# A change to a kernel

A Trainium2 kernel in Tile for eight cores. Each change is traced through the code before it is run; then its result is given, and at the end why.

## The inputs

From the reference program:

~~~python
kernel_name = 'mk_adj_preln_d4_adj_64_1af81e'
~~~

The reference program's inputs, by name, type and shape, before any split over the cores:

~~~text
x: bfloat16 [4096, 64]
adj: bfloat16 [4096, 4096]
L0_gnn_r: bfloat16 [1]
L0_gnn_w_att: bfloat16 [128, 1]
L0_gnn_b_att: bfloat16 [1]
L1_gnn_W: bfloat16 [128, 64]
L1_gnn_b: bfloat16 [64]
L2_gnn_W: bfloat16 [2, 128, 64]
L3_gnn_weight: bfloat16 [64, 64]
L3_gnn_bias: bfloat16 [64]
~~~

## The kernel

This version passes the check below.

~~~python
import contextlib
import concourse.bass as bass
from concourse import mybir
from concourse.masks import make_identity
F32 = mybir.dt.float32
BF = mybir.dt.bfloat16
I16 = mybir.dt.int16
ALU = mybir.AluOpType
AF = mybir.ActivationFunctionType
AX = mybir.AxisListType.X
GROUPS = [list(range(8))]
K = 84
BIG = 1.0e9
TMAX = 0.9999998807907104
ATMAX2 = 16.635532333438686
YMIN = 1.0e-7
FLOOR = 5.0e-8
DSC = 2.0 ** -40
LDSC = 13.862943611198906
def input_shard_spec():
    rows = (("core_a", "core_b", "hbm"), None)
    return {"adj": rows, "x": rows}
def kernel(tc, ins, outs):
    nc = tc.nc
    x, adj = ins["x"], ins["adj"]
    out = outs[0]
    V, A, G, PE = nc.vector, nc.scalar, nc.gpsimd, nc.tensor
    def load_table(set_id):
        A.add_instruction(mybir.InstLoadActFuncSet(
            name=nc.get_next_instruction_name(), engine=mybir.EngineType.Activation,
            ins=[], outs=[], act_func_set_id=set_id))
    with tc.sbuf_pool(name="cst", bufs=1) as cst, tc.sbuf_pool(name="wrk", bufs=2) as wrk, \
            contextlib.ExitStack() as es, \
            tc.manual_schedule(engines={mybir.EngineType.Activation, mybir.EngineType.PE}):
        stp = es.enter_context(tc.sbuf_pool(name="stp", bufs=1))
        def ct(shape, dt, name):
            return cst.tile(shape, dt, name=name)
        def bc(ap, n=4, d=64):
            return ap.unsqueeze(2).broadcast_to([128, n, d])
        xo = ct([128, 4, 64], BF, "xo")
        nc.sync.dma_start(out=xo[:], in_=x.rearrange("(s p) d -> p s d", p=128))
        rb = ct([128, 1], BF, "rb")
        nc.scalar.dma_start(out=rb[:], in_=ins["L0_gnn_r"][:].partition_broadcast(128))
        wat = ct([128, 128], BF, "wat")
        nc.scalar.dma_start(out=wat[:], in_=ins["L0_gnn_w_att"][:, 0].partition_broadcast(128))
        bb = ct([128, 1], BF, "bb")
        nc.sync.dma_start(out=bb[:], in_=ins["L0_gnn_b_att"][:].partition_broadcast(128))
        load_table(6)
        idn = ct([128, 128], BF, "idn")
        make_identity(nc, idn[:])
        epsv = ct([128, 1], F32, "epsv")
        V.memset(epsv[:], 1e-5)
        lnb = ct([128, 1], F32, "lnb")
        V.memset(lnb[:], 1.0e-30)
        yb = ct([128, 1], F32, "yb")
        V.memset(yb[:], -LDSC)
        def s4(name):
            return ct([128, 4], F32, name)
        def s1(name):
            return ct([128, 1], F32, name)
        rf = s1("rf")
        V.tensor_copy(out=rf[:], in_=rb[:])
        bf = s1("bf")
        V.tensor_copy(out=bf[:], in_=bb[:])
        c = s1("c")
        V.tensor_tensor(out=c[:], in0=rf[:], in1=rf[:], op=ALU.mult)
        V.reciprocal(out=c[:], in_=c[:])
        nc_ = s1("nc_")
        V.tensor_scalar(out=nc_[:], in0=c[:], scalar1=-1.0, scalar2=None, op0=ALU.mult)
        c2 = s1("c2")
        V.tensor_scalar(out=c2[:], in0=c[:], scalar1=2.0, scalar2=None, op0=ALU.mult)
        rabs = s1("rabs")
        V.scalar_tensor_tensor(out=rabs[:], in0=rf[:], scalar=-1.0, in1=rf[:], op0=ALU.mult, op1=ALU.max)
        sc = s1("sc")
        V.reciprocal(out=sc[:], in_=rabs[:])
        lsc = s1("lsc")
        A.activation(out=lsc[:], in_=sc[:], func=AF.Ln)
        nlsc = s1("nlsc")
        V.tensor_scalar(out=nlsc[:], in0=lsc[:], scalar1=-1.0, scalar2=None, op0=ALU.mult)
        lmx = s1("lmx")
        V.tensor_scalar(out=lmx[:], in0=rabs[:], scalar1=1.0 - 0.004, scalar2=None, op0=ALU.mult)
        A.activation(out=lmx[:], in_=lmx[:], func=AF.Ln)
        JT = ct([128, 8, 512], BF, "JT")
        V.memset(JT[:], 0.0)
        IT = ct([128, 4, 512], BF, "IT")
        V.memset(IT[:], 0.0)
        jn = stp.tile([128, 4, K], BF, name="jn")
        G.memset(jn[:], 0.0)
        G.memset(jn[:, :, 76:79], 1.0)
        gn32 = ct([128, 4, 34], F32, "gn")
        G.memset(gn32[:], 0.0)
        gn = gn32[:].bitcast(BF)
        IN = stp.tile([128, 4, 4, K], BF, name="IN")
        G.memset(IN[:], 0.0)
        G.memset(IN[:, 3, :, 81:84], 1.0)
        sm = s4("sm")
        V.tensor_reduce(out=sm[:], in_=xo[:], axis=AX, op=ALU.add)
        V.tensor_scalar(out=sm[:], in0=sm[:], scalar1=-1.0 / 64, scalar2=None, op0=ALU.mult)
        xc = stp.tile([128, 4, 64], F32, name="xc")
        V.tensor_tensor(out=xc[:], in0=xo[:], in1=bc(sm[:]), op=ALU.add)
        sq = stp.tile([128, 4, 64], F32, name="sq")
        V.tensor_tensor(out=sq[:], in0=xc[:], in1=xc[:], op=ALU.mult)
        s2 = s4("s2")
        V.tensor_reduce(out=s2[:], in_=sq[:], axis=AX, op=ALU.add)
        A.activation(out=s2[:], in_=s2[:], func=AF.Ln, scale=1.0 / 64, bias=epsv[:])
        rstd = s4("rstd")
        A.activation(out=rstd[:], in_=s2[:], func=AF.Exp, scale=-0.5)
        h = gn[:, :, 0:64]
        V.scalar_tensor_tensor(out=h, in0=xc[:], scalar=0.0, in1=bc(rstd[:]), op0=ALU.max, op1=ALU.mult)
        V.tensor_tensor(out=sq[:], in0=h, in1=h, op=ALU.mult)
        ybb = ct([128, 4, 3], F32, "ybb")
        y2 = ybb[:, :, 0]
        V.tensor_reduce(out=ybb[:, :, 0:1], in_=sq[:], axis=AX, op=ALU.add)
        G.tensor_copy(out=jn[:, :, 0:64], in_=h)
        ly = s4("ly")
        V.tensor_scalar(out=ly[:], in0=y2, scalar1=1e-15, scalar2=None, op0=ALU.max)
        A.activation(out=ly[:], in_=ly[:], func=AF.Ln)
        nn = s4("nn")
        A.activation(out=nn[:], in_=ly[:], func=AF.Exp, scale=0.5)
        tau = s4("tau")
        A.activation(out=tau[:], in_=ly[:], func=AF.Exp, scale=-0.5)
        bj = s4("bj")
        V.tensor_scalar(out=bj[:], in0=y2, scalar1=nc_[:], scalar2=1.0, op0=ALU.mult, op1=ALU.add)
        sgn = ct([128, 4, 2], F32, "sgn")
        pos, neg = sgn[:, :, 0], sgn[:, :, 1]
        V.tensor_scalar(out=pos, in0=bj[:], scalar1=0.0, scalar2=None, op0=ALU.is_ge)
        V.tensor_scalar(out=neg, in0=bj[:], scalar1=0.0, scalar2=None, op0=ALU.is_lt)
        babs = s4("babs")
        V.scalar_tensor_tensor(out=babs[:], in0=bj[:], scalar=-1.0, in1=bj[:], op0=ALU.mult, op1=ALU.max)
        V.tensor_scalar(out=babs[:], in0=babs[:], scalar1=FLOOR, scalar2=None, op0=ALU.max)
        V.tensor_scalar(out=nn[:], in0=nn[:], scalar1=sc[:], scalar2=TMAX, op0=ALU.mult, op1=ALU.min)
        lp = s4("lp")
        A.activation(out=lp[:], in_=nn[:], func=AF.Ln, bias=1.0)
        lm = s4("lm")
        A.activation(out=lm[:], in_=nn[:], func=AF.Ln, scale=-1.0, bias=1.0)
        load_table(2)
        rbabs = gn32[:, :, 33]
        V.reciprocal(out=rbabs, in_=babs[:])
        g1 = s4("g1")
        V.tensor_scalar(out=g1[:], in0=y2, scalar1=c[:], scalar2=1.0, op0=ALU.mult, op1=ALU.add)
        V.tensor_copy(out=gn[:, :, 64], in_=g1[:])
        V.tensor_tensor(out=gn[:, :, 65], in0=g1[:], in1=gn[:, :, 64], op=ALU.subtract)
        pr = stp.tile([128, 2, 4, 64], BF, name="pr")
        lr = ct([128, 2, 4], F32, "lr")
        for a in range(2):
            V.tensor_tensor(out=pr[:, a], in0=h, in1=wat[:, 64 * a:64 * a + 64].unsqueeze(1).broadcast_to([128, 4, 64]), op=ALU.mult)
        V.tensor_reduce(out=lr[:], in_=pr[:], axis=AX, op=ALU.add)
        V.tensor_tensor(out=ybb[:, :, 1:3], in0=sgn[:], in1=bc(babs[:], 4, 2), op=ALU.mult)
        def split3(E, src, dst, cols, n, tag):
            a, m, l = cols
            r = ct([128, 4, n], F32, "sp" + tag)
            E.tensor_copy(out=dst[:, :, a:a + n], in_=src)
            E.tensor_tensor(out=r[:], in0=src, in1=dst[:, :, a:a + n], op=ALU.subtract)
            E.tensor_copy(out=dst[:, :, m:m + n], in_=r[:])
            E.tensor_tensor(out=dst[:, :, l:l + n], in0=r[:], in1=dst[:, :, m:m + n], op=ALU.subtract)
        split3(V, ybb[:], jn, (64, 67, 70), 3, "y")
        V.tensor_copy(out=jn[:, :, 73:75], in_=jn[:, :, 64:65].broadcast_to([128, 4, 2]))
        V.tensor_copy(out=jn[:, :, 75:76], in_=jn[:, :, 67:68])
        V.tensor_copy(out=jn[:, :, 79:81], in_=sgn[:])
        V.tensor_tensor(out=lp[:], in0=lp[:], in1=lm[:], op=ALU.subtract)
        V.tensor_scalar(out=lp[:], in0=lp[:], scalar1=rabs[:], scalar2=0.5, op0=ALU.mult, op1=ALU.mult)
        V.tensor_tensor(out=tau[:], in0=tau[:], in1=lp[:], op=ALU.mult)
        V.tensor_tensor(out=lr[:], in0=lr[:], in1=tau[:].unsqueeze(1).broadcast_to([128, 2, 4]), op=ALU.mult)
        split3(V, lr[:, 1, :].unsqueeze(2), jn, (81, 82, 83), 1, "r")
        jt = stp.tile([K, 512], BF, name="jt")
        GN32 = ct([128, 8, 4, 34], F32, "GN")
        GN = GN32[:].bitcast(BF)
        adjT = ct([128, 32, 512], BF, "adjT")
        with tc.psum_pool(name="pst", bufs=1) as pst:
            pt = pst.tile([K, 4, 128], BF, name="pt")
            for s in range(4):
                PE.transpose(pt[:, s, :], jn[:, s, :], idn[:])
            V.tensor_copy(out=jt[:], in_=pt[:].rearrange("p a b -> p (a b)"))
            with tc.collective(replica_groups=GROUPS, shared_outs=[GN32[:], JT[0:K]], sems=2) as cc:
                rg, ra = cc.sems
                cc.remote_dma_broadcast_einops(GN32[:].rearrange("p r s f -> p r (s f)"), gn32[:].rearrange("p s f -> p (s f)"),
                                               remote_sem=rg, repeat="R p f -> S p R f")
                cc.remote_dma_broadcast_einops(JT[0:K], jt[:], remote_sem=ra, repeat="R p f -> S p R f")
                cc.wait_inc(rg, 16, acquire=[GN32[:]])
                cc.wait_inc(ra, 16, acquire=[JT[0:K]])
            G.tensor_tensor(out=jt[0:1, 0:8], in0=GN[0:1, :, 0, 0], in1=JT[0:1, :, 0], op=ALU.add)
            G.tensor_copy(out=gn[0:1, 0, 0:1], in_=jn[0:1, 0, 0:1])
            G.tensor_tensor(out=adjT[0:1, 0:32:4, 0], in0=jt[0:1, 0:8], in1=gn[0:1, 0, 0:1].broadcast_to([1, 8]), op=ALU.add)
            for q in range(8):
                nc.sync.dma_start_transpose(out=adjT[:, 4 * q:4 * q + 4, :], in_=adj[:, 512 * q:512 * q + 512])
            lown = s4("lown")
            V.tensor_scalar(out=lown[:], in0=lr[:, 0, :], scalar1=bf[:], scalar2=None, op0=ALU.add)
            split3(V, lown[:].unsqueeze(2), IN[:, 3, :, :], (76, 77, 78), 1, "l")
            kap = s4("kap")
            V.tensor_scalar(out=kap[:], in0=rbabs, scalar1=c[:], scalar2=None, op0=ALU.mult)
            km2 = s4("km2")
            V.tensor_scalar(out=km2[:], in0=kap[:], scalar1=-2.0, scalar2=None, op0=ALU.mult)
            hs = stp.tile([128, 4, 64], F32, name="hs")
            V.tensor_tensor(out=hs[:], in0=jn[:, :, 0:64], in1=bc(km2[:]), op=ALU.mult)
            V.tensor_copy(out=IN[:, 0, :, 0:64], in_=hs[:])
            V.tensor_tensor(out=IN[:, 1, :, 0:64], in0=hs[:], in1=IN[:, 0, :, 0:64], op=ALU.subtract)
            split3(V, kap[:].unsqueeze(2), IN[:, 0, :, :], (64, 73, 74), 1, "k")
            V.tensor_copy(out=IN[:, 0, :, 67:68], in_=IN[:, 0, :, 64:65])
            V.tensor_copy(out=IN[:, 0, :, 70:71], in_=IN[:, 0, :, 64:65])
            V.tensor_copy(out=IN[:, 0, :, 75:76], in_=IN[:, 0, :, 73:74])
            kx = s4("kx")
            V.tensor_tensor(out=kx[:], in0=kap[:], in1=y2, op=ALU.mult)
            split3(V, kx[:].unsqueeze(2), IN[:, 0, :, :], (76, 77, 78), 1, "x")
            V.tensor_scalar(out=IN[:, 0, :, 65:72:3], in0=neg.unsqueeze(2).broadcast_to([128, 4, 3]), scalar1=-1.0, scalar2=None, op0=ALU.mult)
            V.tensor_scalar(out=IN[:, 0, :, 66:73:3], in0=pos.unsqueeze(2).broadcast_to([128, 4, 3]), scalar1=-1.0, scalar2=None, op0=ALU.mult)
            V.tensor_scalar(out=IN[:, 2, :, 79], in0=neg, scalar1=BIG, scalar2=None, op0=ALU.mult)
            V.tensor_scalar(out=IN[:, 2, :, 80], in0=pos, scalar1=BIG, scalar2=None, op0=ALU.mult)
            for q in (3, 0, 1, 2):
                pi = pst.tile([K, 4, 128], BF, name="pi%d" % q)
                for s in range(4):
                    PE.transpose(pi[:, s, :], IN[:, q, s, :], idn[:])
                A.activation(out=IT[0:K, q, :], in_=pi[:].rearrange("p a b -> p (a b)"), func=AF.Copy)
        idn2 = ct([128, 128], BF, "idn2")
        G.tensor_scalar(out=idn2[:], in0=idn[:], scalar1=2.0, scalar2=None, op0=ALU.mult)
        onec = ct([128, 1], BF, "onec")
        G.memset(onec[:], 1.0)
        tri = ct([128, 128], BF, "tri")
        car = ct([128, 32], BF, "car")
        wbias = ct([128, 1], F32, "wbias")
        G.memset(wbias[:], 12800.0 - 32768.0)
        G.memset(tri[:], 0.0)
        G.affine_select(out=tri[:], in_=tri[:], compare_op=ALU.is_ge, fill=-128.0, base=0, pattern=[[1, 128]], channel_multiplier=-1)
        G.affine_select(out=tri[:], in_=tri[:], compare_op=ALU.not_equal, fill=32768.0, base=0, pattern=[[1, 128]], channel_multiplier=-1)
        G.memset(car[:], 0.0)
        G.affine_select(out=car[0:32, :], in_=car[0:32, :], compare_op=ALU.is_ge, fill=-128.0, base=0, pattern=[[1, 32]], channel_multiplier=-1)
        w1 = ct([64, 2, 64], BF, "w1")
        nc.scalar.dma_start(out=w1[:], in_=ins["L1_gnn_W"].rearrange("(a d) f -> d a f", a=2))
        w2 = ct([64, 2, 2, 64], BF, "w2")
        nc.scalar.dma_start(out=w2[:], in_=ins["L2_gnn_W"].rearrange("h (a d) f -> d h a f", a=2))
        w3 = ct([64, 64], BF, "w3")
        nc.scalar.dma_start(out=w3[:], in_=ins["L3_gnn_weight"][:, :])
        b1b = ct([128, 64], BF, "b1b")
        nc.scalar.dma_start(out=b1b[:], in_=ins["L1_gnn_b"][:].partition_broadcast(128))
        b3b = ct([128, 64], BF, "b3b")
        nc.scalar.dma_start(out=b3b[:], in_=ins["L3_gnn_bias"][:].partition_broadcast(128))
        es.close()
        lat = es.enter_context(tc.sbuf_pool(name="lat", bufs=1))
        bpool = lat
        B = lat.tile([128, 32, 512], BF, name="B")
        blk_es = contextlib.ExitStack()
        blk = blk_es.enter_context(tc.sbuf_pool(name="blk", bufs=3))
        blw = blk_es.enter_context(tc.sbuf_pool(name="blw", bufs=8))
        v = ct([128, 4, 66], F32, "v")
        NQ = 16
        AHEAD = 8
        with tc.manual_schedule(engines={mybir.EngineType.DVE, mybir.EngineType.Pool}), \
                tc.psum_pool(name="psu", bufs=3) as psu, tc.psum_pool(name="psz", bufs=2) as psz, \
                tc.psum_pool(name="psv", bufs=1) as psv:
            va = psv.tile([128, 4, 128], F32, name="va")
            st = [dict() for _ in range(NQ)]
            def rs_of(q, u):
                t = 2 * q + u
                return t // 4, t % 4
            def jts(q, u):
                r, s = rs_of(q, u)
                return JT[:, r, 128 * s:128 * s + 128]
            def rbs(q, u):
                r, s = rs_of(q, u)
                return GN32[:, r, s, 33:34]
            def Bq(q):
                return B[:, 2 * q:2 * q + 2, :].rearrange("p a b -> p (a b)")
            def sigma(q):
                px = psz.tile([128, 2, 512], F32, name="pz")
                for u in range(2):
                    PE.matmul(px[:, u, :], jts(q, u), IT[:, 3, :], start=True, stop=True)
                A.activation(out=Bq(q), in_=px[:].rearrange("p a b -> p (a b)"), func=AF.Sigmoid)
            def mask(q):
                G.tensor_tensor(out=Bq(q), in0=Bq(q), in1=adjT[:, 2 * q:2 * q + 2, :].rearrange("p a b -> p (a b)"), op=ALU.mult)
            def dist(q, act, pool):
                wb = blw.tile([128, 1024], BF, name="wb")
                D = blw.tile([128, 1024], BF, name="D")
                for u in range(2):
                    pu = psu.tile([128, 512], F32, name="pu")
                    PE.matmul(pu[:], jts(q, u), IT[:, 0, :], start=True, stop=False)
                    PE.matmul(pu[:], jts(q, u), IT[:, 1, :], start=False, stop=True)
                    sl = slice(512 * u, 512 * u + 512)
                    if act and u == 1:
                        A.activation(out=wb[:, sl], in_=pu[:], func=AF.Abs, scale=rbs(q, u))
                    else:
                        V.tensor_scalar(out=wb[:, sl], in0=pu[:], scalar1=rbs(q, u), scalar2=YMIN, op0=ALU.mult, op1=ALU.max)
                V.tensor_scalar(out=D[:], in0=wb[:], scalar1=1.0, scalar2=None, op0=ALU.add)
                (G if pool else V).tensor_tensor(out=D[:], in0=D[:], in1=wb[:], op=ALU.mult)
                st[q].update(wb=wb, D=D)
            def rootd(q):
                lD = blk.tile([128, 1024], F32, name="lD", bufs=2)
                A.activation(out=lD[:], in_=st[q]["D"][:], func=AF.Ln, scale=DSC, bias=lnb[:])
                Y = blk.tile([128, 1024], BF, name="Y")
                A.activation(out=Y[:], in_=lD[:], func=AF.Exp, scale=-0.5, bias=yb[:])
                st[q]["Y"] = Y
            def zsum(q):
                P = st[q]["D"]
                V.tensor_tensor(out=P[:], in0=P[:], in1=st[q]["Y"][:], op=ALU.mult)
                pz = psz.tile([128, 2, 512], F32, name="pz")
                wb = st[q]["wb"]
                for u in range(2):
                    PE.matmul(pz[:, u, :], idn2[:], wb[:, 512 * u:512 * u + 512], start=True, stop=False)
                    PE.matmul(pz[:, u, :], jts(q, u), IT[:, 2, :], start=False, stop=False)
                for u in range(2):
                    PE.matmul(pz[:, u, :], idn2[:], P[:, 512 * u:512 * u + 512], start=False, stop=True)
                st[q]["pz"] = pz
            def logz(q):
                Lg = blk.tile([128, 1024], BF, name="Lg")
                A.activation(out=Lg[:], in_=st[q]["pz"][:].rearrange("p a b -> p (a b)"), func=AF.Ln, bias=1.0)
                st[q]["Lg"] = Lg
            def weigh(q):
                Lg, Y = st[q]["Lg"], st[q]["Y"]
                for u in range(2):
                    sl = slice(512 * u, 512 * u + 512)
                    V.tensor_scalar(out=Lg[:, sl], in0=Lg[:, sl], scalar1=ATMAX2, scalar2=rbs(q, u), op0=ALU.min, op1=ALU.mult)
                V.tensor_tensor(out=Lg[:], in0=Lg[:], in1=Y[:], op=ALU.mult)
                V.tensor_tensor(out=Lg[:], in0=Lg[:], in1=Bq(q), op=ALU.mult)
            def agg(q):
                W = st[q]["Lg"]
                for u in range(2):
                    t = 2 * q + u
                    for s in range(4):
                        PE.matmul(va[:, s, 0:66], W[:, 512 * u + 128 * s:512 * u + 128 * s + 128], GN[:, t // 4, t % 4, 0:66],
                                  start=(t == 0 and s == 0), stop=(t == 31), skip_group_check=True)
            def nonzero(q):
                V.tensor_scalar(out=Bq(q), in0=adjT[:, 2 * q:2 * q + 2, :].rearrange("p a b -> p (a b)"), scalar1=0.0, scalar2=None, op0=ALU.not_equal)
            def count(q):
                for u in range(2):
                    t = 2 * q + u
                    for s in range(4):
                        PE.matmul(va[:, s, 66 + t:67 + t], B[:, t, 128 * s:128 * s + 128], onec[:], start=False, stop=True, skip_group_check=True)
            MA = 12
            for q in range(NQ):
                sigma(q)
                if q < AHEAD:
                    dist(q, False, False)
                if q < MA:
                    mask(q)
            load_table(6)
            for k in range(NQ + 5):
                if k < NQ:
                    rootd(k)
                if 0 <= k - 1 < NQ:
                    zsum(k - 1)
                if 0 <= k - 2 < NQ:
                    logz(k - 2)
                if AHEAD <= k - 1 + AHEAD < NQ:
                    dist(k - 1 + AHEAD, True, True)
                if k % 2 == 1 and MA + k // 2 < NQ:
                    mask(MA + k // 2)
                if 0 <= k - 2 < NQ:
                    weigh(k - 2)
                if 0 <= k - 3 < NQ:
                    agg(k - 3)
                    nonzero(k - 3)
                if 0 <= k - 5 < NQ:
                    count(k - 5)
            V.tensor_copy(out=v[:], in_=va[:, :, 0:66])
            cnt = ct([128, 4, 32], BF, "cnt")
            V.tensor_copy(out=cnt[:], in_=va[:, :, 66:98])
        blk_es.close()
        late = es.enter_context(tc.sbuf_pool(name="late", bufs=1))
        Wt = B
        pa = es.enter_context(tc.psum_pool(name="pa", bufs=1))
        psx = es.enter_context(tc.psum_pool(name="psx", bufs=3))
        cT = ct([128, 512], BF, "cT")
        G.memset(cT[:], 0.0)
        def counts():
            pc = psx.tile([32, 4, 128], BF, name="pw")
            for s in range(4):
                PE.transpose(pc[:, s, :], cnt[:, s, :], idn[:])
            A.activation(out=cT[0:32, :], in_=pc[:].rearrange("p a b -> p (a b)"), func=AF.Copy)
        wnext = [0]
        def weights(n):
            for t in range(wnext[0], min(32, wnext[0] + n)):
                pw = psx.tile([128, 512], F32, name="pw")
                PE.matmul(pw[:], tri[:], Wt[:, t, :], start=True, stop=False)
                PE.matmul(pw[:], car[:, t:t + 1].broadcast_to([128, 128]), cT[:], start=False, stop=True)
                A.activation(out=Wt[:, t, :].bitcast(I16), in_=pw[:], func=AF.Relu, bias=wbias[:])
            wnext[0] = min(32, wnext[0] + n)
        def big(name, dt=F32):
            return wrk.tile([128, 4, 64], dt, name=name)
        def w4(name):
            return wrk.tile([128, 4], F32, name=name)
        def rowsum(dst, a, b):
            t = big("rs")
            V.tensor_tensor(out=t[:], in0=a, in1=b, op=ALU.mult)
            V.tensor_reduce(out=dst, in_=t[:], axis=AX, op=ALU.add)
        def powr(dst, src, e, scale=1.0, bias=0.0):
            t = w4("lnt")
            A.activation(out=t[:], in_=src, func=AF.Ln, scale=scale, bias=bias)
            A.activation(out=dst, in_=t[:], func=AF.Exp, scale=e)
        acl = s4("acl")
        V.tensor_scalar(out=acl[:], in0=bj[:], scalar1=1e-15, scalar2=None, op0=ALU.max)
        racl = s4("racl")
        V.reciprocal(out=racl[:], in_=acl[:])
        gi = s4("gi")
        V.scalar_tensor_tensor(out=gi[:], in0=acl[:], scalar=0.5, in1=rbabs, op0=ALU.mult, op1=ALU.mult)
        cB = s4("cB")
        V.tensor_tensor(out=cB[:], in0=bj[:], in1=gi[:], op=ALU.mult)
        cx2 = s4("cx2")
        V.tensor_scalar(out=cx2[:], in0=y2, scalar1=c[:], scalar2=None, op0=ALU.mult)
        sox = s4("sox")
        V.tensor_reduce(out=sox[:], in_=xo[:], axis=AX, op=ALU.add)
        counts()
        weights(2)
        hv = w4("hv")
        rowsum(hv[:], h, v[:, :, 0:64])
        sv = w4("sv")
        V.tensor_tensor(out=sv[:], in0=v[:, :, 64], in1=v[:, :, 65], op=ALU.add)
        t1 = big("t1")
        G.tensor_tensor(out=t1[:], in0=v[:, :, 0:64], in1=bc(cB[:]), op=ALU.mult)
        cA = w4("cA")
        V.scalar_tensor_tensor(out=cA[:], in0=hv[:], scalar=c2[:], in1=sv[:], op0=ALU.mult, op1=ALU.subtract)
        V.tensor_tensor(out=cA[:], in0=cA[:], in1=gi[:], op=ALU.mult)
        sup = big("sup")
        V.tensor_tensor(out=sup[:], in0=h, in1=bc(cA[:]), op=ALU.mult)
        V.tensor_tensor(out=sup[:], in0=sup[:], in1=t1[:], op=ALU.add)
        un2 = w4("un2")
        rowsum(un2[:], sup[:], sup[:])
        weights(2)
        lu = w4("lu")
        V.tensor_scalar(out=lu[:], in0=un2[:], scalar1=1e-15, scalar2=None, op0=ALU.max)
        A.activation(out=lu[:], in_=lu[:], func=AF.Ln)
        un = w4("un")
        A.activation(out=un[:], in_=lu[:], func=AF.Exp, scale=0.5, bias=lsc[:])
        uinv = w4("uinv")
        A.activation(out=uinv[:], in_=lu[:], func=AF.Exp, scale=-0.5, bias=nlsc[:])
        hsu = w4("hsu")
        rowsum(hsu[:], h, sup[:])
        th = w4("th")
        V.tensor_tensor(out=th[:], in0=un[:], in1=racl[:], op=ALU.mult)
        V.tensor_scalar(out=th[:], in0=th[:], scalar1=40.0, scalar2=None, op0=ALU.min)
        A.activation(out=th[:], in_=th[:], func=AF.Exp, scale=2.0)
        V.tensor_scalar(out=un[:], in0=th[:], scalar1=1.0, scalar2=None, op0=ALU.add)
        V.reciprocal(out=un[:], in_=un[:])
        V.scalar_tensor_tensor(out=th[:], in0=th[:], scalar=-1.0, in1=un[:], op0=ALU.add, op1=ALU.mult)
        weights(4)
        sf = w4("sf")
        V.tensor_tensor(out=sf[:], in0=th[:], in1=uinv[:], op=ALU.mult)
        n1 = w4("n1")
        V.scalar_tensor_tensor(out=n1[:], in0=hsu[:], scalar=c2[:], in1=sf[:], op0=ALU.mult, op1=ALU.mult)
        ys = w4("ys")
        V.tensor_tensor(out=ys[:], in0=un2[:], in1=sf[:], op=ALU.mult)
        V.scalar_tensor_tensor(out=ys[:], in0=ys[:], scalar=c[:], in1=sf[:], op0=ALU.mult, op1=ALU.mult)
        V.tensor_scalar(out=n1[:], in0=n1[:], scalar1=1.0, scalar2=None, op0=ALU.add)
        dn = w4("dn")
        V.tensor_tensor(out=dn[:], in0=cx2[:], in1=ys[:], op=ALU.mult)
        V.tensor_tensor(out=dn[:], in0=dn[:], in1=n1[:], op=ALU.add)
        V.tensor_scalar(out=dn[:], in0=dn[:], scalar1=1e-15, scalar2=None, op0=ALU.max)
        V.reciprocal(out=dn[:], in_=dn[:])
        V.tensor_tensor(out=n1[:], in0=n1[:], in1=ys[:], op=ALU.add)
        V.tensor_tensor(out=n1[:], in0=n1[:], in1=dn[:], op=ALU.mult)
        n2 = w4("n2")
        V.tensor_tensor(out=n2[:], in0=bj[:], in1=sf[:], op=ALU.mult)
        V.tensor_tensor(out=n2[:], in0=n2[:], in1=dn[:], op=ALU.mult)
        o0 = big("o0")
        t2 = big("t2")
        V.tensor_tensor(out=o0[:], in0=h, in1=bc(n1[:]), op=ALU.mult)
        V.tensor_tensor(out=t2[:], in0=sup[:], in1=bc(n2[:]), op=ALU.mult)
        V.tensor_tensor(out=o0[:], in0=o0[:], in1=t2[:], op=ALU.add)
        on = w4("on")
        rowsum(on[:], o0[:], o0[:])
        V.tensor_scalar(out=on[:], in0=on[:], scalar1=1e-15, scalar2=None, op0=ALU.max)
        A.activation(out=on[:], in_=on[:], func=AF.Ln)
        A.activation(out=on[:], in_=on[:], func=AF.Exp, scale=-0.5, bias=lmx[:])
        so = w4("so")
        V.tensor_reduce(out=so[:], in_=o0[:], axis=AX, op=ALU.add)
        V.tensor_scalar(out=on[:], in0=on[:], scalar1=1.0, scalar2=None, op0=ALU.min)
        weights(3)
        xr = ct([128, 4, 64], F32, "xr")
        V.tensor_tensor(out=o0[:], in0=o0[:], in1=bc(on[:]), op=ALU.mult)
        V.tensor_tensor(out=xr[:], in0=o0[:], in1=xo[:], op=ALU.add)
        V.tensor_tensor(out=so[:], in0=so[:], in1=on[:], op=ALU.mult)
        V.tensor_tensor(out=so[:], in0=so[:], in1=sox[:], op=ALU.add)
        ev = [[late.tile([128, 8, 2, 66 if i == 0 else 64], BF, name="ev%d%d" % (i, k)) for k in range(2)] for i in range(2)]
        evf = late.tile([128, 8, 2, 2, 64], BF, name="evf")
        if True:
            def stats(src, total=None):
                m = w4("lnm")
                if total is None:
                    V.tensor_reduce(out=m[:], in_=src, axis=AX, op=ALU.add)
                V.tensor_scalar(out=m[:], in0=m[:] if total is None else total, scalar1=-1.0 / 64, scalar2=None, op0=ALU.mult)
                xcb = big("xcb", BF)
                V.tensor_tensor(out=xcb[:], in0=src, in1=bc(m[:]), op=ALU.add)
                va_ = w4("lnv")
                rowsum(va_[:], xcb[:], xcb[:])
                rs = w4("lnr")
                powr(rs[:], va_[:], -0.5, scale=1.0 / 64, bias=epsv[:])
                return xcb, rs
            def transposed(hb, relu):
                ph = pa.tile([64, 4, 128], BF, name="ph")
                for s in range(4):
                    PE.transpose(ph[:, s, :], hb[:, s, :], idn[:])
                hT = wrk.tile([64, 4, 128], BF, name="hT")
                if relu:
                    V.tensor_scalar(out=hT[:], in0=ph[:], scalar1=0.0, scalar2=None, op0=ALU.max)
                else:
                    V.tensor_copy(out=hT[:], in_=ph[:])
                return hT
            def project(hT, w, n):
                py = pa.tile([128, 4, n], F32, name="py", padded_shape=[128, 4, 128])
                for s in range(4):
                    PE.matmul(py[:, s, :], hT[:, s, :], w, start=True, stop=True, skip_group_check=True)
                return py
            def evac(dst, src, rs):
                if rs is None:
                    V.tensor_copy(out=dst, in_=src)
                else:
                    V.tensor_tensor(out=dst, in0=src, in1=bc(rs[:]), op=ALU.mult)
            def gather(bufs, mine, n):
                with tc.collective(replica_groups=GROUPS, shared_outs=[bufs[0][:], bufs[1][:]], sems=2) as cc:
                    for k in range(2):
                        cc.remote_dma_broadcast_einops(bufs[k][:].rearrange("p r s f -> p r (s f)"),
                                                       mine[:, 2 * k:2 * k + 2, :].rearrange("p s f -> p (s f)"),
                                                       remote_sem=cc.sems[k], repeat="R p f -> S p R f")
                    for k in range(2):
                        cc.wait_inc(cc.sems[k], 16, acquire=[bufs[k][:]])
            def aggregate(bufs, adjm, own, n):
                pz = pa.tile([128, 4, n], F32, name="pz", padded_shape=[128, 4, 128])
                first = True
                if own is not None:
                    for s in range(4):
                        PE.matmul(pz[:, s, :], idn[:], own[:, s, :], start=first, stop=False, skip_group_check=True)
                        first = False
                for k in range(2):
                    for r in range(8):
                        for a in range(2):
                            t = 4 * r + 2 * k + a
                            for s in range(4):
                                PE.matmul(pz[:, s, :], adjm[:, t, 128 * s:128 * s + 128], bufs[k][:, r, a, :],
                                          start=first, stop=(k == 1 and r == 7 and a == 1), skip_group_check=True)
                                first = False
                return pz
            xcb, rs = stats(xr[:], so[:])
            hT = transposed(xcb, True)
            py = project(hT, w1[:].rearrange("d a f -> d (a f)"), 128)
            mine = wrk.tile([128, 4, 66], BF, name="mine1")
            G.memset(mine[:, :, 64:66], 1.0)
            evac(mine[:, :, 0:64], py[:, :, 64:128], rs)
            gather(ev[0], mine, 66)
            weights(5)
            c1 = big("c1")
            V.tensor_tensor(out=c1[:], in0=py[:, :, 0:64], in1=bc(rs[:]), op=ALU.mult)
            V.tensor_tensor(out=c1[:], in0=c1[:], in1=b1b[:].unsqueeze(1).broadcast_to([128, 4, 64]), op=ALU.add)
            pz = aggregate(ev[0], adjT, mine, 66)
            weights(5)
            deg = w4("deg")
            V.tensor_scalar(out=deg[:], in0=pz[:, :, 64], scalar1=1.0, scalar2=None, op0=ALU.max)
            V.reciprocal(out=deg[:], in_=deg[:])
            z = big("z")
            V.tensor_tensor(out=z[:], in0=pz[:, :, 0:64], in1=bc(deg[:]), op=ALU.mult)
            V.tensor_tensor(out=z[:], in0=z[:], in1=c1[:], op=ALU.add)
            V.tensor_scalar(out=z[:], in0=z[:], scalar1=0.0, scalar2=None, op0=ALU.max)
            zn = w4("zn")
            rowsum(zn[:], z[:], z[:])
            V.tensor_scalar(out=zn[:], in0=zn[:], scalar1=1e-24, scalar2=None, op0=ALU.max)
            powr(zn[:], zn[:], -0.5)
            V.tensor_tensor(out=z[:], in0=z[:], in1=bc(zn[:]), op=ALU.mult)
            V.tensor_tensor(out=xr[:], in0=xr[:], in1=z[:], op=ALU.add)
            xcb, rs = stats(xr[:])
            load_table(0)
            hT = transposed(xcb, True)
            for hop in range(2):
                py = project(hT, w2[:, hop, :, :].rearrange("d a f -> d (a f)"), 128)
                mine = big("mine", BF)
                evac(mine[:], py[:, :, 0:64], rs if hop == 0 else None)
                gather(ev[1], mine, 64)
                weights(4)
                own = big("own", BF)
                evac(own[:], py[:, :, 64:128], rs if hop == 0 else None)
                pz = aggregate(ev[1], adjT, own, 64)
                if hop == 0:
                    hb = big("hb", BF)
                    A.activation(out=hb[:], in_=pz[:], func=AF.Tanh)
                    hT = transposed(hb, False)
                else:
                    A.activation(out=z[:], in_=pz[:], func=AF.Tanh)
                    load_table(6)
            V.tensor_tensor(out=xr[:], in0=xr[:], in1=z[:], op=ALU.add)
            weights(4)
            xcb, rs = stats(xr[:])
            hT = transposed(xcb, True)
            py = project(hT, w3[:, :], 64)
            mine = big("mine", BF)
            evac(mine[:], py[:], rs)
            gather(ev[1], mine, 64)
            V.tensor_tensor(out=xr[:], in0=xr[:], in1=b3b[:].unsqueeze(1).broadcast_to([128, 4, 64]), op=ALU.add)
            weights(32)
            pz = aggregate(ev[1], Wt, None, 64)
            fin = wrk.tile([128, 4, 64], BF, name="fin")
            V.scalar_tensor_tensor(out=fin[:], in0=pz[:], scalar=float(2 ** 27), in1=xr[:], op0=ALU.mult, op1=ALU.add)
            with tc.collective(replica_groups=GROUPS, shared_outs=[evf[:]], sems=1) as cc:
                (recv,) = cc.sems
                cc.remote_dma_broadcast_einops(evf[:].rearrange("p r a s f -> p r (a s f)"), fin[:].rearrange("p a b -> p (a b)"),
                                               remote_sem=recv, repeat="R p f -> S p R f")
                cc.wait_inc(recv, 16, acquire=[evf[:]])
            nc.sync.dma_start(out=out[:, :].rearrange("(r s p) d -> p r s d", s=4, p=128),
                              in_=evf[:].rearrange("p r a s d -> p r (a s) d"))
~~~

## The check

Each version is built for the chip and then run in the instruction-level simulator with its race detector on. The run must end, and the outputs must be finite and agree with the reference within bounds. A version can fail by a data race, a semaphore race, a deadlock, NaN or inf, wrong values, a read of memory that it has not written, or a refusal by the build. The simulator fills memory that was never written with NaN and refuses most reads of bytes that still belong to an earlier tile. Tile gives a tile its slot at its first write; tiles of one tag take their slots in the order in which the code first writes them, while other ready work may be reordered; a deadlock over slots is found when the kernel is built.

## Change 1, to the kernel above

~~~diff
--- before.py
+++ after.py
@@ -239,10 +239,10 @@
         B = lat.tile([128, 32, 512], BF, name="B")
         blk_es = contextlib.ExitStack()
         blk = blk_es.enter_context(tc.sbuf_pool(name="blk", bufs=3))
-        blw = blk_es.enter_context(tc.sbuf_pool(name="blw", bufs=8))
+        blw = blk_es.enter_context(tc.sbuf_pool(name="blw", bufs=12))
         v = ct([128, 4, 66], F32, "v")
         NQ = 16
-        AHEAD = 8
+        AHEAD = 11
         with tc.manual_schedule(engines={mybir.EngineType.DVE, mybir.EngineType.Pool}), \
                 tc.psum_pool(name="psu", bufs=3) as psu, tc.psum_pool(name="psz", bufs=2) as psz, \
                 tc.psum_pool(name="psv", bufs=1) as psv:
@@ -266,15 +266,20 @@
                 A.activation(out=Bq(q), in_=px[:].rearrange("p a b -> p (a b)"), func=AF.Sigmoid)
             def mask(q):
                 G.tensor_tensor(out=Bq(q), in0=Bq(q), in1=adjT[:, 2 * q:2 * q + 2, :].rearrange("p a b -> p (a b)"), op=ALU.mult)
+            def dist_pe(q):
+                st[q]["pu"] = []
+                for u in range(2):
+                    pu = psu.tile([128, 512], F32, name="pu")
+                    PE.matmul(pu[:], jts(q, u), IT[:, 0, :], start=True, stop=False)
+                    PE.matmul(pu[:], jts(q, u), IT[:, 1, :], start=False, stop=True)
+                    st[q]["pu"].append(pu)
             def dist(q, act, pool):
                 wb = blw.tile([128, 1024], BF, name="wb")
                 D = blw.tile([128, 1024], BF, name="D")
                 for u in range(2):
-                    pu = psu.tile([128, 512], F32, name="pu")
-                    PE.matmul(pu[:], jts(q, u), IT[:, 0, :], start=True, stop=False)
-                    PE.matmul(pu[:], jts(q, u), IT[:, 1, :], start=False, stop=True)
+                    pu = st[q]["pu"][u]
                     sl = slice(512 * u, 512 * u + 512)
-                    if act and u == 1:
+                    if act and u == 0:
                         A.activation(out=wb[:, sl], in_=pu[:], func=AF.Abs, scale=rbs(q, u))
                     else:
                         V.tensor_scalar(out=wb[:, sl], in0=pu[:], scalar1=rbs(q, u), scalar2=YMIN, op0=ALU.mult, op1=ALU.max)
@@ -284,12 +289,14 @@
             def rootd(q):
                 lD = blk.tile([128, 1024], F32, name="lD", bufs=2)
                 A.activation(out=lD[:], in_=st[q]["D"][:], func=AF.Ln, scale=DSC, bias=lnb[:])
-                Y = blk.tile([128, 1024], BF, name="Y")
+                Y = blk.tile([128, 1024], BF, name="Y", bufs=5)
                 A.activation(out=Y[:], in_=lD[:], func=AF.Exp, scale=-0.5, bias=yb[:])
                 st[q]["Y"] = Y
+            def prod(q):
+                P = st[q]["D"]
+                V.tensor_tensor(out=P[:], in0=P[:], in1=st[q]["Y"][:], op=ALU.mult)
             def zsum(q):
                 P = st[q]["D"]
-                V.tensor_tensor(out=P[:], in0=P[:], in1=st[q]["Y"][:], op=ALU.mult)
                 pz = psz.tile([128, 2, 512], F32, name="pz")
                 wb = st[q]["wb"]
                 for u in range(2):
@@ -324,31 +331,38 @@
                     for s in range(4):
                         PE.matmul(va[:, s, 66 + t:67 + t], B[:, t, 128 * s:128 * s + 128], onec[:], start=False, stop=True, skip_group_check=True)
             MA = 12
+            dist_pe(0)
             for q in range(NQ):
                 sigma(q)
                 if q < AHEAD:
-                    dist(q, False, False)
+                    dist(q, q % 2 == 1, q < 2)
+                    dist_pe(q + 1)
                 if q < MA:
                     mask(q)
             load_table(6)
-            for k in range(NQ + 5):
+            for k in range(NQ + 6):
+                d = AHEAD + k
+                if d < NQ:
+                    dist(d, k % 2 == 0, True)
                 if k < NQ:
                     rootd(k)
                 if 0 <= k - 1 < NQ:
-                    zsum(k - 1)
+                    prod(k - 1)
                 if 0 <= k - 2 < NQ:
                     logz(k - 2)
-                if AHEAD <= k - 1 + AHEAD < NQ:
-                    dist(k - 1 + AHEAD, True, True)
+                if 0 <= k - 4 < NQ:
+                    agg(k - 4)
+                    nonzero(k - 4)
+                if 0 <= k - 3 < NQ:
+                    weigh(k - 3)
+                if 0 <= k - 5 < NQ:
+                    count(k - 5)
+                if 0 <= k - 1 < NQ:
+                    zsum(k - 1)
+                if d + 1 < NQ:
+                    dist_pe(d + 1)
                 if k % 2 == 1 and MA + k // 2 < NQ:
                     mask(MA + k // 2)
-                if 0 <= k - 2 < NQ:
-                    weigh(k - 2)
-                if 0 <= k - 3 < NQ:
-                    agg(k - 3)
-                    nonzero(k - 3)
-                if 0 <= k - 5 < NQ:
-                    count(k - 5)
             V.tensor_copy(out=v[:], in_=va[:, :, 0:66])
             cnt = ct([128, 4, 32], BF, "cnt")
             V.tensor_copy(out=cnt[:], in_=va[:, :, 66:98])
~~~

### Trace

1. Hunks in order.
 - `blw` goes from 8 to 12 buffers (tags `wb` and `D`, [128,1024] BF, 2048 B per partition each). `AHEAD` goes from 8 to 11.
 - New `dist_pe(q)` writes two `pu` tiles (tag `pu`, 3 PSUM slots) and stores them in `st[q]["pu"]`. `dist` now reads that list, and its ACT half moves from u=1 to u=0.
 - Tag `Y` gets `bufs=5`. `prod(q)` takes the in-place multiply of `D` out of `zsum`.
 - The first loop is primed with `dist_pe(0)` and calls `dist(q, q % 2 == 1, q < 2)`, then `dist_pe(q + 1)`.
 - The second loop has 22 trips. `dist` moves to the head of the trip, `agg`/`nonzero` move to k-4, `weigh` to k-3, and `zsum` and `dist_pe` to late in the trip.

2. Space. Growth is 2 tags × 4 × 2048 = 16384 B plus 2 × 2048 for `Y`, 20 KiB in all. Large items:
 - `cst`: JT 8192, IT 4096, GN32 4352, adjT 32768, and about 9 KB of smaller tiles, near 58 KB.
 - B: 32768.
 - `blk`: lD 8192, Y 10240, Lg 6144.
 - `blw`: 24 × 2048 = 49152.
 - `wrk`: roughly 24 KB over two buffers.
 The sum is about 189 KB, near 185 KiB, against the 208 KiB or so that the Trainium skill gives as usable per partition. The margin is well above 5 KiB. PSUM is unchanged at 3 + 4 + 1 = 8 banks.

3. Does every `dist(q)` find its `pu`? Before the first loop `dist_pe(0)` runs. Trips 0..10 run `dist(0..10)`, each followed by `dist_pe(1..11)`. In the second loop k=0 gives d=11, whose tiles exist, and then `dist_pe(12)`. At k=4, d=15 reads the tiles from the end of k=3, and `d + 1 < NQ` is false. Each index is written exactly once before it is read.

4. Can `pu` run out of its 3 slots? When `dist_pe(q+1)` is issued, both readers of q's tiles already stand earlier in code order. At most two tiles are pending a read, so no circular wait arises on this tag.

5. Operands. For u=0 the ACT form is `A.activation(out=wb[:, sl], in_=pu[:], func=AF.Abs, scale=rbs(q, u))`, with PSUM in, SBUF out and a [128,1] scale, as was used before for u=1. Abs now also runs between sigmoids; the Trainium skill says that cheap functions such as abs are in every table set. The Pool multiply in `dist(0)` and `dist(1)` reads only `D` and `wb` in SBUF, so no PSUM operand reaches GpSimd.

6. Order of the engines. The outer context lists `Activation` and `PE`, and the inner one lists `DVE` and `Pool`: `tc.manual_schedule(engines={mybir.EngineType.DVE, mybir.EngineType.Pool})`. All four compute queues therefore take their instructions as the code writes them. The definition of `manual_schedule` is not printed; this reading follows its name and use.

7. Tag `D`: how many are live? Its first write is `V.tensor_scalar(out=D[:], in0=wb[:], ...)` on VectorE. Its last uses are `prod(q)` on VectorE and then the matmuls `PE.matmul(pz[:, u, :], idn2[:], P[:, ...], start=False, stop=True)` in `zsum(q)`. The first loop allocates q = 0..10, which is 11 slots, with no release. At k=0, `dist(11)` takes the twelfth slot. `rootd(0)` reads D(0), and `prod(-1)` and `zsum(-1)` are skipped. All 12 slots are now occupied, and none has had its last use.

8. Trip k=1. The head has `d = AHEAD + k` = 12 and `if d < NQ: dist(d, ...)`, so `dist(12)` asks for a thirteenth `D`. Is a slot free? The oldest is D(0), still to be used by `prod(0)` and `zsum(0)`. Both are in trip 1, but below `dist(12)`. On VectorE the order is: two `tensor_scalar` into wb(12), `tensor_scalar` into D(12), later `prod(0)`. D(12) waits for the release of D(0), and that release waits for `prod(0)`, which is behind D(12) on the same VectorE queue. The cycle closes.

9. Could another `D` be released instead? D(1) to D(11) have their `prod` in trips 2 to 12, all later still. Could the PE break the cycle by running `zsum(0)` early? Its last two matmuls read `P`, the result of `prod(0)`, so they wait too. Pool and ACT hold nothing that frees a `D`: the Pool multiply of `dist(12)` itself needs D(12).

10. Tag `wb` at the same point. wb(12) needs wb(0), whose last readers are the first matmuls of `zsum(0)`. These do not need `prod(0)`, so PE might get that far: before them on PE stand only `dist_pe(12)` and older work. This tag alone need not close a cycle on the queues. `D` does, whichever way `wb` resolves.

11. Is the count right against the old code? There, `AHEAD` = 8 filled 8 slots with q = 0..7. At k=1, `zsum(0)`, with its multiply, stood above `dist(k - 1 + AHEAD)` = `dist(8)`. The ninth tile therefore came after the last uses of the first. The new order with d = 11 + k needs k-1..k+11 live at the head of trip k, 13 tiles against 12 slots.

12. Remaining places.
 - `Y`: rootd(k) writes, weigh(k-3) reads, so 4 are live of 5.
 - `Lg`: at `logz(k-2)` the live tiles are k-4, k-3 and k-2, 3 of 3. `agg(k-4)` follows but is the last use of a tile that only `logz(k-1)` replaces, so it fits.
 - `pz`: `logz(k-2)` precedes `zsum(k-1)`, at most two slots.
 - `nonzero(k-4)` overwrites Bq(k-4) after `weigh(k-4)` read it one trip earlier, and `count(k-5)` follows `nonzero(k-5)` by one trip.
 - Masks 12..15 fall in k=1,3,5,7, ahead of `weigh(12)` at k=15.
 - The last `count(15)` is at k=20, within 22 trips.

13. Weighing. Space, PSUM slots, operands and the shifted stages hold. The one fault is the thirteenth `D` at k=1, requested on VectorE ahead of the `prod(0)` that must free a slot. It depends on no timing, and because slots are settled at the build, the cycle should be found there. The residual doubt is the unseen definition of `manual_schedule`: if VectorE could be reordered, `prod(0)` could go first. The forecast is a deadlock over slots.

Verdict before the run: it deadlocks (chance of passing: 8 in 100).

### Result

The version deadlocked.

~~~text
concourse.bass_interp.DeadlockException: Deadlock detected!
Tile D_599 (needed by I-602, InstTensorScalarPtr from kernel.py::286) is waiting for a slot of tag 'D' (without tag= or offset=, a tile's tag is its name) of pool 'blw' (bufs=12); all of that tag's slots are held by D_378, D_395, D_412, D_429, D_446, D_463, D_480, D_497, D_514, D_531, D_548, D_583.
If the tiles on a line above must be live at the same time, raise bufs= for their tag or give some of them another tag.
Core 0, ins I-603, InstTensorTensor from kernel.py::287 deadlocked waiting for instruction I-602, InstTensorScalarPtr from kernel.py::286 to complete in instruction I-603
Core 0, ins I-608, InstTensorTensor from kernel.py::297 deadlocked waiting for instruction I-602, InstTensorScalarPtr from kernel.py::286 to start in instruction I-608
Core 0, ins I-614, InstMatmult from kernel.py::306 deadlocked waiting for instruction I-608, InstTensorTensor from kernel.py::297 to complete in instruction I-614
Core 0, ins I-615, InstMatmult from kernel.py::306 deadlocked waiting for instruction I-608, InstTensorTensor from kernel.py::297 to complete in instruction I-615
Core 0, ins I-615, InstMatmult from kernel.py::306 deadlocked waiting for instruction I-614, InstMatmult from kernel.py::306 to start in instruction I-615
Core 0, ins I-617, InstMatmult from kernel.py::273 deadlocked waiting for instruction I-615, InstMatmult from kernel.py::306 to start in instruction I-617
Core 0, ins I-618, InstMatmult from kernel.py::274 deadlocked waiting for instruction I-617, InstMatmult from kernel.py::273 to start in instruction I-618
Core 0, ins I-620, InstMatmult from kernel.py::273 deadlocked waiting for instruction I-617, InstMatmult from kernel.py::273 to start in instruction I-620
Core 0, ins I-620, InstMatmult from kernel.py::273 deadlocked waiting for instruction I-618, InstMatmult from kernel.py::274 to start in instruction I-620
[cut]
~~~

## Trying a fix

Steps 7, 8 and 11 of the trace found this fault. D_599, first written by I-602, finds all 12 slots of tag 'D' held, D_378 to D_583; the multiply I-608, which is `prod(0)`, waits for I-602 to start. A repair must supply thirteen slots for `D` and `wb`, keeping `AHEAD = 11`.

~~~diff
--- before.py
+++ after.py
@@ -240,5 +240,5 @@
         blk_es = contextlib.ExitStack()
         blk = blk_es.enter_context(tc.sbuf_pool(name="blk", bufs=3))
-        blw = blk_es.enter_context(tc.sbuf_pool(name="blw", bufs=12))
+        blw = blk_es.enter_context(tc.sbuf_pool(name="blw", bufs=13))
         v = ct([128, 4, 66], F32, "v")
         NQ = 16
~~~

At the head of trip k, `dist(11 + k)` needs tiles k-1 to k+11 live, thirteen of each tag. Tile k+12 follows one trip later, after `zsum(k - 1)` in code order, so no cycle remains. The pool grows by 4096 B per partition to 53248, and the total comes near 188 KiB of about 208. A fault in the shifted stages could have been hidden, but `Y`, `Lg`, `pz` and `pu` fit their slots. Chance of passing: 87 in 100.

The patched version passed the check.

The run passes, so the thirteenth slot cures the fault and `AHEAD = 11` stays with every stage of the change; it gives up 4096 B per partition. The cause's "thirteen slots for `D` and `wb`" is too strong: only `D` needs them, since the first matmuls of `zsum` free `wb` without `prod`; `wb` merely shares `bufs`. Nor must a repair add slots: with `dist(d)` placed between `zsum(k - 1)` and `dist_pe(d + 1)` in the trip, twelve would do by the same count; that order was not tried. The patched version was not run on a chip.

## Why change 1 failed

Tile releases a slot only after its tile's last use, and queues kept in code order cannot bring that use forward. A first write therefore waits for work behind itself when the use that must free its slot, or something which that use depends on, stands behind it on its own queue, as `prod(0)` does here. Before the change, eight slots sufficed because `zsum(k - 1)`, multiply included, stood above `dist(k - 1 + AHEAD)` in the trip.

On a chip. The build stops while the instructions are being ordered, so no program exists and nothing reaches a chip.

The trace in hindsight. The forecast was right, and steps 7, 8 and 11 decided it. Step 6 rested on a guess about `manual_schedule`; I-608 waiting for I-602 "to start" bears out that VectorE keeps code order here. Step 10 left open whether `wb` also blocks; the message names only tag `D`. The trace named no second fault, and the patched version, with only `bufs` raised to 13, passes, which bears out that the space and the slots of `pu`, `Y`, `Lg` and `pz` suffice.

To carry over. When a software pipeline's stages are reordered or its lookahead raised on queues kept in code order, count the tiles of each tag live at the point of each new first write, including those whose last use stands later in the same trip, and compare with `bufs`. A count above `bufs` closes a cycle where the use that must free the slot waits, through queue order or data, for the stalled write or for work behind it.
